# A change to a kernel

A Trainium2 kernel in raw Bass. Each change is traced through the code before it is run; then its result is given, and at the end why.

## The inputs

The reference program's inputs, by name, type and shape:

~~~text
x: float32 [1250, 512]
src: int32 [20000]
dst: int32 [20000]
edge_weight: float32 [20000]
L0_gnn_W1: float32 [512, 512]
L0_gnn_b1: float32 [512]
L0_gnn_W2: float32 [512, 512]
L0_gnn_b2: float32 [512]
L0_gnn_W_ih: float32 [1536, 512]
L0_gnn_W_hh: float32 [1536, 512]
L0_gnn_b_ih: float32 [1536]
L0_gnn_b_hh: float32 [1536]
L0_gnn_W_fc: float32 [512, 512]
L0_gnn_b_fc: float32 [512]
L1_gnn_W1: float32 [512, 512]
L1_gnn_b1: float32 [512]
L1_gnn_gamma: float32 [512]
L1_gnn_beta: float32 [512]
L1_gnn_W2: float32 [512, 512]
L1_gnn_b2: float32 [512]
L2_gnn_gate_W: float32 [512, 4]
L2_gnn_gate_b: float32 [4]
L2_gnn_Wl: float32 [4, 2, 512, 512]
L2_gnn_bl: float32 [4, 2, 512]
L2_gnn_Wr: float32 [4, 2, 512, 512]
L3_gnn_W: float32 [512, 512]
~~~

## The kernel

This version passes the check below. Parts that the changes do not touch are left out, as marked.

~~~python
from contextlib import ExitStack
import concourse.bass as bass
from concourse import mybir
ACT = mybir.ActivationFunctionType
ALU = mybir.AluOpType
AX = mybir.AxisListType
F32 = mybir.dt.float32
F16 = mybir.dt.float16
BF16 = mybir.dt.bfloat16
I32 = mybir.dt.int32
N, D, E = 1250, 512, 20000
P = 128
NP, NT = 125, 10
KT = D // P
EP, ET = 125, 160
EH = ET // 2
WD = 25
NW = N // WD
RING = 4
NCH = [(0, 417), (417, 834), (834, 1250)]
NE = 4
LN_EPS = 1e-5
HS = 4096.0
ROUND = 1.5 * 2.0 ** 24
GMAX = ET * (NW + 1)
WSLOT = KT * D
def layout(nc, io):
    ctx = ExitStack()
    with ctx:
        def sb(name, shape, dt=F32):
            return ctx.enter_context(nc.sbuf_tensor(name, shape, dt))
        def sem(name):
            return ctx.enter_context(nc.semaphore(name))
# ... lines 34 to 36 left out
        r1 = sb("r1", [P, KT, N])
        r2 = sb("r2", [P, KT, N])
        hn = sb("hn", [P, NT, D])
        ws = sb("ws", [P, 2 * WSLOT])
        psum = ctx.enter_context(nc.psum_tensor("psum", [P, 8, 512], F32))
# ... lines 42 to 45 left out
        inv_row = big[:, tail:tail + N]
        invdeg_row = big[:, tail + N:tail + 2 * N]
        l1_bias = big[:, tail:tail + D]
        hn_f = hn[:].rearrange("p t d -> p (t d)")
        r2_f = r2[:].rearrange("p k n -> p (k n)")
        fc_bias = r2_f[:, 4400:4400 + D]
        def weight(ap):
            return ap.rearrange("p (k n) -> p k n", k=KT)
        def wslot(i):
            return weight(ws[:, i * WSLOT:(i + 1) * WSLOT])
        w_fc = weight(hn_f[:, 0:WSLOT])
# ... lines 57 to 59 left out
        at = 4 * WSLOT
        agg_x = [big[:, tail:tail + N], big[:, tail + N:tail + 2 * N], adj[:, at:at + N], adj[:, at + N:at + 2 * N]]
        l2_bias = adj[:, at + 2 * N:at + 2 * N + D]
        at += 2 * N + D
        l2_tmp = [adj[0:NP, at + i * D:at + (i + 1) * D] for i in range(2)]
        iota16 = r2_f[:, 0:625].bitcast(F16)
        src_hot = r2_f[:, 625:625 * (1 + RING)].bitcast(BF16)
        dst_hot = r2_f[:, 3125:3125 + RING * 50].bitcast(BF16)
        zero_b = r2_f[:, 3400:3400 + 250].bitcast(BF16)
        e_stage = hn_f[:, 0:750].rearrange("p (a h e) -> p a h e", a=3, h=2)
        e_int = hn_f[:, 750:1250].bitcast(I32).rearrange("p (a h e) -> p a h e", a=2, h=2)
        e_col = hn_f[:, 1250:1250 + 3 * ET].rearrange("p (a t) -> p a t", a=3)
        e_src, e_dst, e_w = e_col[:, 0], e_col[:, 1], e_col[:, 2]
        w_part = hn_f[:, 1730:2370].rearrange("p (t a) -> p t a", a=4)
        w_bf = hn_f[:, 2370:2450].bitcast(BF16)
        w_res = hn_f[:, 2610:2610 + 2 * ET].rearrange("p (a t) -> p a t", a=2)
        t_lim = hn_f[0:EH, 2930:2934].rearrange("p (a h) -> p a h", a=2)
        w_lim = hn_f[:, 2934:2936]
        tile_no = hn_f[:, 2936:2936 + 2 * ET].rearrange("p (a t) -> p a t", a=2)
        hit = hn_f[:, 3256:3416]
        hit_b = hn_f[:, 3416:3416 + ET]
        span = hn_f[:, 3576:3578]
        row = hn_f[0:1, 3578:3578 + 6 * NW].rearrange("p (a w) -> p a w", a=6)
        cparts = [a.rearrange("p (t c) -> p t c", t=NT) for a in (hn_f[:, 3880:4630], r2_f[:, 3650:4400])]
        ident = sb("ident", [P, P])
        ones = sb("ones", [P, P])
        bounds = sb("bounds", [1, 5, NW], I32)
        inv_col = sb("inv_col", [P, NT])
# ... lines 88 to 111 left out
        minus_half = sb("minus_half", [P, 1])
        ebias = sb("ebias", [P, KT])
        warm = sb("warm", [P, 1])
        d_cnt = nc.dram_tensor("edge_counts", [NT, NP, N], F32, kind="Internal").ap()
        d_wt = nc.dram_tensor("edge_weights", [NT, NP, N], F32, kind="Internal").ap()
        d_adj = nc.dram_tensor("adj_rows", [NT, NP, N], F32, kind="Internal").ap()
        d_invdeg = nc.dram_tensor("invdeg", [NP, N], F32, kind="Internal").ap()
        sems = {}
        def s(name):
            if name not in sems:
                sems[name] = sem(name)
            return sems[name]
        block = ctx.enter_context(nc.Block())
        def w_rows(dst_ap, src):
            return dst_ap, src.rearrange("(k p) n -> p k n", p=P)
        def tiles(ap):
            return ap.rearrange("t p n -> p t n")
        @block.sync
        def _(sp):
            for a, name in enumerate(("src", "dst")):
                sp.dma_start(e_int[0:EH, a], io[name].rearrange("(h q e) -> q h e", h=2, e=EP)).then_inc(s("edges_in"), 16)
            sp.dma_start(e_stage[0:EH, 2], io["edge_weight"].rearrange("(h q e) -> q h e", h=2, e=EP)).then_inc(s("edges_in"), 16)
            sp.dma_start(r1[:], io["xT"].rearrange("(k p) n -> p k n", p=P)).then_inc(s("xcols_in"), 16)
            sp.dma_start(*w_rows(wslot(0), io["W1"])).then_inc(s("w1_in"), 16)
            sp.dma_start(*w_rows(wslot(1), io["W2"])).then_inc(s("w2_in"), 16)
            sp.dma_start(bcol[:], io["bcol"]).then_inc(s("small_in"), 16)
            sp.dma_start(gate_w[:], io["gate_W"].rearrange("(k p) e -> p k e", p=P)).then_inc(s("small_in"), 16)
            sp.dma_start(gate_b[:], io["gate_b"].partition_broadcast(P)).then_inc(s("small_in"), 16)
            sp.dma_start(xr[0:NP], io["x"].rearrange("(t p) d -> p t d", p=NP)).then_inc(s("x_in"), 16)
            sp.dma_start(fc_bias, io["b_fc"].partition_broadcast(P)).then_inc(s("bfc_in"), 16)
            sp.wait_ge(s("win_counts"), NW)
            for h in range(2):
                half = slice(5 * h, 5 * h + 5)
                sp.dma_start(tiles(d_cnt[half]), adj_v[0:NP, half]).then_inc(s(f"cnt_out{h}"), 16)
            sp.wait_ge(s("win_weights"), NW + 2)
            sp.dma_start(tiles(d_wt), wt_v[0:NP]).then_inc(s("wt_out"), 16)
            sp.wait_ge(s("invdeg_ready"), 1)
            sp.dma_start(d_invdeg, invdeg_row[0:NP]).then_inc(s("invdeg_out"), 16)
            sp.wait_ge(s("tr_stored"), 3 * NT)
            sp.dma_start(tiles(d_adj), wt_v[0:NP]).then_inc(s("adj_out"), 16)
            sp.wait_ge(s("h2_done"), NT)
            for g, place in enumerate((weight(whh[0]), weight(whh[1]), wslot(1))):
                sp.dma_start(*w_rows(place, io["W_hhT"][:, g * D:(g + 1) * D])).then_inc(s("whh_in"), 16)
            sp.wait_ge(s("whh_split"), 2)
            sp.dma_start(*w_rows(wslot(0), io["W_ihT"][:, 0:D])).then_inc(s("wih_in0"), 16)
            sp.wait_ge(s("whh_split"), 3)
            sp.dma_start(*w_rows(wslot(1), io["W_ihT"][:, D:2 * D])).then_inc(s("wih_in1"), 16)
            sp.wait_ge(s("conv2_done"), 12)
            sp.dma_start(*w_rows(w_fc, io["W_fc"])).then_inc(s("wfc_in"), 16)
            sp.wait_ge(s("adj_out"), 16)
            sp.dma_start(adj_v[0:NP], tiles(d_adj)).then_inc(s("adj_in"), 16)
            sp.wait_ge(s("pre_done"), 12)
            sp.dma_start(*w_rows(wslot(0), io["W_ihT"][:, 2 * D:3 * D])).then_inc(s("wih_in2"), 16)
            sp.wait_ge(s("pre_done"), 36)
            sp.dma_start(*w_rows(wslot(0), io["l1_W1"])).then_inc(s("l1w1_in"), 16)
            sp.dma_start(*w_rows(wslot(1), io["l1_W2"])).then_inc(s("l1w2_in"), 16)
            for c in range(2):
                sp.wait_ge(s(f"gru_put{c}"), N + 1)
            sp.dma_start(l1_bias, io["l1_b1"].partition_broadcast(P)).then_inc(s("l1b1_in"), 16)
            sp.dma_start(invdeg_row[0:NP], d_invdeg).then_inc(s("invdeg_in"), 16)
            sp.wait_ge(s("cnt_out0"), 16)
            sp.wait_ge(s("cnt_out1"), 16)
            sp.dma_start(wt_v[0:NP], tiles(d_cnt)).then_inc(s("cnt_in"), 16)
            sp.wait_ge(s("l1h1_stored"), NT)
            sp.dma_start(l1_bias, io["l1_b2"].partition_broadcast(P)).then_inc(s("l1b2_in"), 16)
            sp.wait_ge(s("l1out_done"), NT)
            with sp.Fori(0, NE) as e:
                sp.wait_ge(s("layer1_done"), e * 12)
                for m, name in enumerate(("Wl0", "Wr0")):
                    sp.dma_start(l2w[m], io[name][bass.ds(e, 1)].rearrange("e (k p) n -> p (e k) n", p=P)).then_inc(s("ew0_in"), 16)
                sp.wait_ge(s("eout_stored"), e * NT)
                sp.dma_start(l2_bias, io["bl1"][bass.ds(e, 1)].rearrange("e d -> (e d)").partition_broadcast(P)).then_inc(s("eb_in"), 16)
                for m, name in enumerate(("Wl1", "Wr1")):
                    sp.dma_start(l2w[2 + m], io[name][bass.ds(e, 1)].rearrange("e (k p) n -> p (e k) n", p=P)).then_inc(s("ew1_in"), 16)
            sp.dma_start(*w_rows(wslot(0), io["l3_W"])).then_inc(s("l3w_in"), 16)
            sp.wait_ge(s("eadd"), NE * NT)
            sp.wait_ge(s("wt_out"), 16)
            sp.dma_start(adj_v[0:NP], tiles(d_wt)).then_inc(s("wt_in"), 16)
            for t in range(NT):
                sp.wait_ge(s("final_ln"), t + 1)
                sp.dma_start(io["out"][t * NP:(t + 1) * NP], xr[0:NP, t]).then_inc(s("out_stored"), 16)
            sp.wait_ge(s("out_stored"), 16 * NT)
        @block.gpsimd
        def _(pool):
            pool.memset(ident[:], 0.0).then_inc(s("ident0"), 1)
            pool.memset(ones[:], 1.0).then_inc(s("const"), 1)
            pool.memset(zero_b, 0.0).then_inc(s("const"), 1)
            pool.memset(minus_half[:], -0.5).then_inc(s("const"), 1)
            pool.memset(big[:, N * 12:], 0.0).then_inc(s("const"), 1)
            pool.wait_ge(s("ident0"), 1)
            pool.affine_select(out=ident[:], in_=ident[:], compare_op=ALU.not_equal, fill=1.0, base=0,
                               pattern=[[-1, P]], channel_multiplier=1).then_inc(s("const"), 1)
            small = dict(allow_small_or_imprecise_dtypes=True)
            pool.iota(iota16, [[1, N]], base=0, channel_multiplier=0, **small).then_inc(s("const"), 1)
            pool.iota(tile_no[:, 0], [[1, ET]], base=1, channel_multiplier=0, **small).then_inc(s("const"), 1)
            pool.iota(tile_no[:, 1], [[-1, ET]], base=ET, channel_multiplier=0, **small).then_inc(s("const"), 1)
            pool.iota(w_lim, [[WD, 2]], base=0, channel_multiplier=WD, **small).then_inc(s("const"), 1)
            pool.sem_inc(s("win_weights"), 2)
            with pool.Fori(0, NW // 2) as i:
                for u in range(2):
                    w = 2 * i + u
                    c = cparts[u][0:NP]
                    pool.wait_ge(s("parts_ready"), w + 1)
                    pool.tensor_tensor(c[:, :, 0:WD], c[:, :, 0:WD], c[:, :, WD:2 * WD], ALU.add).then_inc(s("parts_half"), 1)
                    pool.wait_ge(s("parts_half"), w + 1)
                    pool.tensor_tensor(c[:, :, 0:WD], c[:, :, 0:WD], c[:, :, 2 * WD:3 * WD], ALU.add).then_inc(s("parts_sum"), 1)
                    pool.wait_ge(s("parts_sum"), w + 1)
                    pool.tensor_copy(wt_v[0:NP, :, bass.ds(w * WD, WD)], c[:, :, 0:WD]).then_inc(s("win_weights"), 1)
            for c, (n0, n1) in enumerate(NCH):
                pool.wait_ge(s("deg1"), c + 1)
                pool.tensor_tensor(inv_row[:, n0:n1], inv_row[:, n0:n1], minus_half[:, 0:1].to_broadcast([P, n1 - n0]), ALU.pow).then_inc(s("inv_ready"), 1)
            pool.wait_ge(s("wmax_part"), 1)
            pool.partition_all_reduce(wmax[:, 7:8], wmax[:, 6:7], P, bass.bass_isa.ReduceOp.max).then_inc(s("wmax_all"), 1)
            for c in range(2):
                pool.sem_inc(s(f"gru_kept{c}"), 2)
            with pool.Fori(0, N // 2) as i:
                for u in range(2):
                    t = 2 * i + u
                    for c in range(2):
                        pool.wait_ge(s(f"gru_upd{c}"), t + 1)
                        pool.tensor_copy(r1[:, 2 * c:2 * c + 2, bass.ds(t, 1)], upd[:, 1 - u, c, 2:14:7]).then_inc(s(f"gru_kept{c}"), 1)
            for n in range(4 * NT + KT):
                p = slice(0, P) if NT <= n < NT + KT else slice(0, NP)
                pool.wait_ge(s("var"), n + 1)
                pool.tensor_tensor(mv[p, 2:3], mv[p, 2:3], minus_half[p, 0:1], ALU.pow).then_inc(s("root"), 1)
        @block.tensor
        def _(pe):
            mm = nc.tensor.matmul
            def out_rows(i, bank0, done, stored, base=0):
                if i >= 4:
                    pe.wait_ge(s(stored), base + i - 3)
                return psum[:, bank0 + i % 4]
            def rows_product(name, bank0, cols, w, base=0, before=None):
                for t in range(NT):
                    if before:
                        before(t)
                    o = out_rows(t, bank0, None, f"{name}_stored", base)
                    for k in range(KT):
                        m = mm(o[0:NP], cols[:, k, t * NP:(t + 1) * NP], w[:, k], start=(k == 0), stop=(k == KT - 1))
                    m.then_inc(s(f"{name}_done"), 1)
            def agg_cols(name, bank0, rows, mat):
                i = 0
                for f in range(KT):
                    for n0, n1 in NCH:
                        o = out_rows(i, bank0, None, f"{name}_stored")
                        for t in range(NT):
                            m = mm(o[:, 0:n1 - n0], rows[0:NP, t, f * P:(f + 1) * P], mat[0:NP, t, n0:n1],
                                   start=(t == 0), stop=(t == NT - 1))
                        m.then_inc(s(f"{name}_done"), 1)
                        i += 1
            def turn(name, t, bank0):
                pe.wait_ge(s(f"{name}_ln"), t + 1)
                if t >= 4:
                    pe.wait_ge(s(f"{name}_turned"), t - 3)
                for k in range(KT):
                    m = nc.tensor.transpose(psum[:, bank0 + t % 4, k * NP:(k + 1) * NP], xr[0:NP, t, k * P:(k + 1) * P], ident[0:NP, 0:NP])
                m.then_inc(s(f"{name}_turn"), 1)
            pe.wait_ge(s("const"), 9)
            pe.wait_ge(s("edges_f"), 1)
            for a in range(3):
                for h in range(2):
                    m = nc.tensor.transpose(psum[0:EP, a, h * EH:(h + 1) * EH], e_stage[0:EH, a, h], ident[0:EH, 0:EH])
            m.then_inc(s("edges_turn"), 1)
            pe.wait_ge(s("limits"), 1)
            for a in range(2):
                for h in range(2):
                    m = mm(psum[0:NW, 3, a * ET + h * EH:a * ET + (h + 1) * EH], t_lim[:, a, h:h + 1].to_broadcast([EH, NW]), ident[0:EH, 0:EH],
                           start=True, stop=True, skip_group_check=True)
            m.then_inc(s("limits_all"), 1)
            pe.wait_ge(s("span"), 1)
            for a in range(2):
                m = mm(psum[0:1, 4, a * NW:(a + 1) * NW], span[0:NW, a:a + 1], ident[0:NW, 0:NW], start=True, stop=True, skip_group_check=True)
            m.then_inc(s("span_row"), 1)
            pe.wait_ge(s("bounds"), 1)
            with pe.Fori(0, NW // 2) as i:
                for u in range(2):
                    w = 2 * i + u
                    blocks = pe.value_load(bounds[0:1, 2, bass.ds(w, 1)], min_val=1, max_val=ET)
                    before = pe.value_load(bounds[0:1, 4, bass.ds(w, 1)], min_val=0, max_val=GMAX)
                    pe.wait_ge(s("win_read"), w + 1)
                    for b in range(2):
                        mm(psum[0:NP, 2 * u + b, 0:500], zero_b[0:NP, 0:NP], zero_b[0:NP], start=True, stop=False, skip_group_check=True)
                    with pe.Fori(0, blocks) as j:
                        g = before + j
                        slot = pe.snap(g % RING)
                        pe.wait_ge(s("hot_ready"), g + 1)
                        for t in range(NT):
                            m = mm(psum[0:NP, 2 * u + t // 5, (t % 5) * 100:(t % 5) * 100 + 100],
                                   src_hot[0:EP, bass.ds(slot * N + t * NP, NP)], dst_hot[0:EP, bass.ds(slot * 100, 100)],
                                   start=False, stop=False, skip_group_check=True)
                        m.then_inc(s("hot_used"), 1)
                    for b in range(2):
                        m = mm(psum[0:NP, 2 * u + b, 0:1], zero_b[0:NP, 0:NP], zero_b[0:NP, 0:1], start=False, stop=True, skip_group_check=True)
                    m.then_inc(s("win_done"), 1)
            pe.wait_ge(s("win_counts"), NW)
            for c, (n0, n1) in enumerate(NCH):
                for t in range(NT):
                    m = mm(psum[:, 4 + c, 0:n1 - n0], ones[0:NP], adj_v[0:NP, t, n0:n1], start=(t == 0), stop=(t == NT - 1))
                m.then_inc(s("deg"), 1)
            pe.wait_ge(s("xcols_in"), 16)
            pe.wait_ge(s("w1_in"), 16)
            pe.wait_ge(s("win_read"), NW + 2)
            rows_product("h1", 0, r1, wslot(0))
            pe.wait_ge(s("inv_ready"), 3)
            for t in range(NT):
                m = mm(psum[0:NP, 7, t:t + 1], inv_row[0:1, t * NP:(t + 1) * NP], ones[0:1, 0:1], start=True, stop=True, skip_group_check=True)
            m.then_inc(s("inv_col_done"), 1)
            pe.wait_ge(s("h1_stored"), NT)
            pe.wait_ge(s("norm"), NT)
            agg_cols("conv1", 4, hn, adj_v)
            for d in range(NT):
                for q in range(3):
                    n = 3 * d + q
# ... lines 325 to 348 left out
            def gru_gate(u, c, kc, g):
                for j in range(2):
                    at = (4 if g == 2 else 3) * j
                    for k in range(2):
                        for part in range(2):
                            m = mm(psum[:, 4 * c + g, at:at + 2], whh16[g][:, part, 2 * kc + k, (2 * c + j) * P:(2 * c + j + 1) * P],
                                   h16[:, u, kc, k], start=(kc == 0 and j == 0 and k == 0 and part == 0),
                                   stop=(kc == 1 and k == 1 and part == 1), skip_group_check=True)
                return m
# ... lines 358 to 449 left out
        def _(act):
            def take_cols(name, bank0, dst, func, bias=None, base=0, bias_at=None):
                i = 0
                for f in range(KT):
                    for n0, n1 in NCH:
                        act.wait_ge(s(f"{name}_done"), base + i + 1)
                        o = psum[:, bank0 + i % 4, 0:n1 - n0]
                        to = dst[f][:, n0:n1] if isinstance(dst, list) else dst[:, f, n0:n1]
# ... lines 458 to 462 left out
                        i += 1
            def take_rows(name, bank0, base=0):
                for t in range(NT):
                    act.wait_ge(s(f"{name}_done"), base + t + 1)
                    nc.scalar.copy(hn[0:NP, t], psum[0:NP, bank0 + t % 4]).then_inc(s(f"{name}_stored"), 1)
            def take_turned(name, bank0):
                for t in range(NT):
                    act.wait_ge(s(f"{name}_turn"), t + 1)
                    nc.scalar.copy(r2[:, :, t * NP:(t + 1) * NP], psum[:, bank0 + t % 4, 0:4 * NP].rearrange("p (k n) -> p k n", k=KT)).then_inc(s(f"{name}_turned"), 1)
            act.sem_inc(s("win_read"), 2)
            with act.Fori(0, NW // 2) as i:
                for u in range(2):
                    w = 2 * i + u
                    acc = psum[0:NP, 2 * u:2 * u + 2, 0:500].rearrange("p b (t c) -> p b t c", c=100)
                    act.wait_ge(s("win_done"), w + 1)
                    nc.scalar.copy(adj_v[0:NP, :, bass.ds(w * WD, WD)].rearrange("p (b t) c -> p b t c", b=2), acc[:, :, :, 0:WD]).then_inc(s("win_counts"), 1)
                    act.wait_ge(s("win_weights"), w + 1)
                    nc.scalar.copy(cparts[u][0:NP].rearrange("p (b t) c -> p b t c", b=2), acc[:, :, :, WD:4 * WD]).then_inc(s("parts_ready"), 1)
                    act.wait_ge(s("parts_ready"), w + 1)
                    act.sem_inc(s("win_read"), 1)
            act.wait_ge(s("win_weights"), NW + 2)
            take_rows("h1", 0)
            act.wait_ge(s("small_in"), 48)
# ... lines 486 to 491 left out
            def put(t, c, g):
                columns = psum[:, 4 * c + 2, 3:8:4] if g == 2 else psum[:, 4 * c + g, 2:6:3]
                return nc.scalar.copy(columns, big[:, bass.ds(t * 12 + c * 6 + 2 * g, 2)])
# ... lines 495 to 501 left out
                    def gate_r(c):
                        act.wait_ge(s(f"gru_r_sum{c}"), t + 1)
                        nc.scalar.activation(mul_n[:, c, 3:8:4], sum_rz[:, c, 0, 2:6:3], ACT.Sigmoid).then_inc(s(f"gru_r{c}"), 1)
                    def gate_z(c):
                        act.wait_ge(s(f"gru_z_sum{c}"), t + 1)
                        nc.scalar.activation(upd_mul[:, c, 2:14:7], sum_rz[:, c, 1, 2:6:3], ACT.Sigmoid).then_inc(s(f"gru_z{c}"), 1)
                    def gate_n(c):
                        act.wait_ge(s(f"gru_n_sum{c}"), t + 1)
                        nc.scalar.activation(upd_add[:, c, 0:14:7], sum_n[:, c, 3:8:4], ACT.Tanh).then_inc(s(f"gru_n{c}"), 1)
# ... lines 511 to 524 left out
            for f in range(KT):
                act.wait_ge(s("bn_ready"), f + 1)
                nc.scalar.activation(r1[:, f], r1[:, f], ACT.Relu, scale=bnc[:, 0, f:f + 1], bias=bnc[:, 1, f:f + 1]).then_inc(s("l1norm"), 1)
            take_turned("l1out", 4)
            act.wait_ge(s("gate_in"), 1)
# ... lines 530 to 532 left out
            with act.Fori(0, NE // 2) as ei:
                for u in range(2):
                    e = 2 * ei + u
                    b0, b1 = (0, 4) if u == 0 else (4, 0)
                    nc.scalar.copy(ebias[:], blc[:, bass.ds(e * KT, KT)]).then_inc(s("ebias"), 1)
                    act.wait_ge(s("ebias"), e + 1)
                    i = 0
# ... lines 540 to 549 left out
        def _(dve):
            v = nc.vector
            linked, roots = [0], [0]
            def link(ins):
                linked[0] += 1
                ins.then_inc(s("dve_link"), 1)
                dve.wait_ge(s("dve_link"), linked[0])
            def ln_rows(t, name):
                x = xr[0:NP, t]
                link(v.bn_stats(stat[0:NP, 0], x))
                link(v.bn_aggr(mv[0:NP, 0:2], stat[0:NP, 0]))
                roots[0] += 1
                v.tensor_scalar(mv[0:NP, 2:3], mv[0:NP, 1:2], LN_EPS, None, ALU.add).then_inc(s("var"), 1)
                dve.wait_ge(s("root"), roots[0])
                v.tensor_scalar(x, x, mv[0:NP, 0:1], mv[0:NP, 2:3], ALU.subtract, ALU.mult).then_inc(s(name), 1)
            dve.wait_ge(s("edges_in"), 48)
            link(v.tensor_copy(e_stage[0:EH, 0:2], e_int[0:EH]))
            dve.sem_inc(s("edges_f"), 1)
            link(v.tensor_reduce(t_lim[:, 0], e_stage[0:EH, 1], AX.X, ALU.min))
            link(v.tensor_reduce(t_lim[:, 1], e_stage[0:EH, 1], AX.X, ALU.max))
            dve.sem_inc(s("limits"), 1)
            dve.wait_ge(s("edges_turn"), 1)
            link(v.tensor_copy(e_col[0:EP], psum[0:EP, 0:3, 0:ET]))
            link(v.memset(w_part[0:EP, :, 0], 1.0))
            rest = e_w
            for a in range(3):
                link(v.tensor_copy(w_bf[0:EP], rest[0:EP]))
                link(v.tensor_copy(w_part[0:EP, :, a + 1], w_bf[0:EP]))
                if a < 2:
                    link(v.tensor_tensor(w_res[0:EP, a], rest[0:EP], w_bf[0:EP], ALU.subtract))
                    rest = w_res[:, a]
            dve.wait_ge(s("const"), 9)
            dve.wait_ge(s("limits_all"), 1)
            link(v.tensor_scalar(hit[0:NW], psum[0:NW, 3, 0:ET], w_lim[0:NW, 1:2], None, ALU.is_lt))
            link(v.scalar_tensor_tensor(out=hit_b[0:NW], in0=psum[0:NW, 3, ET:2 * ET], scalar=w_lim[0:NW, 0:1], in1=hit[0:NW], op0=ALU.is_ge, op1=ALU.mult))
            for a in range(2):
                link(v.tensor_tensor(hit[0:NW], hit_b[0:NW], tile_no[0:NW, a], ALU.mult))
                link(v.tensor_reduce(span[0:NW, a:a + 1], hit[0:NW], AX.X, ALU.max))
            dve.sem_inc(s("span"), 1)
            dve.wait_ge(s("span_row"), 1)
            last, first, count, total, before = (row[:, a] for a in range(5))
            link(v.tensor_scalar(first, psum[0:1, 4, NW:2 * NW], -1.0, float(ET), ALU.mult, ALU.add))
            link(v.tensor_scalar(first, first, float(ET - 1), None, ALU.min))
            link(v.tensor_copy(last, psum[0:1, 4, 0:NW]))
            link(v.scalar_tensor_tensor(out=last, in0=first, scalar=1.0, in1=last, op0=ALU.add, op1=ALU.max))
            link(v.tensor_tensor(count, last, first, ALU.subtract))
            link(v.tensor_tensor_scan(total, ones[0:1, 0:NW], count, 0.0, ALU.mult, ALU.add))
            link(v.tensor_tensor(before, total, count, ALU.subtract))
            offset = row[:, 5]
            link(v.tensor_scalar(before, before, float(ET), None, ALU.add))
            link(v.tensor_tensor(offset, before, first, ALU.subtract))
            for a, val in enumerate((first, last, count, offset, before)):
                link(v.tensor_copy(bounds[:, a], val))
            dve.sem_inc(s("bounds"), 1)
            dve.sem_inc(s("hot_used"), RING + ET)
            dve.sem_inc(s("hot_ready"), ET)
            with dve.Fori(0, NW) as w:
                tile0 = dve.value_load(bounds[0:1, 0, bass.ds(w, 1)], min_val=0, max_val=ET - 1)
                end = dve.value_load(bounds[0:1, 1, bass.ds(w, 1)], min_val=1, max_val=ET)
                offset = dve.value_load(bounds[0:1, 3, bass.ds(w, 1)], min_val=0, max_val=GMAX)
                with dve.Fori(tile0, end) as tile:
                    g = offset + tile
                    slot = dve.snap(g % RING)
                    dve.wait_ge(s("hot_used"), g + 1)
                    v.tensor_scalar(src_hot[0:EP, bass.ds(slot * N, N)], iota16[0:EP], e_src[0:EP, bass.ds(tile, 1)], None, ALU.is_equal)
                    v.scalar_tensor_tensor(
                        out=dst_hot[0:EP, bass.ds(slot * 100, 100)].rearrange("p (a c) -> p a c", a=4),
                        in0=iota16[0:EP, bass.ds(w * WD, WD)].unsqueeze(1).broadcast_to([EP, 4, WD]), scalar=e_dst[0:EP, bass.ds(tile, 1)],
                        in1=w_part[0:EP, bass.ds(tile, 1), :].rearrange("p t a -> p (t a)").unsqueeze(2).broadcast_to([EP, 4, WD]),
                        op0=ALU.is_equal, op1=ALU.mult).then_inc(s("hot_ready"), 1)
            dve.wait_ge(s("x_in"), 16)
            dve.wait_ge(s("bfc_in"), 16)
            link(v.tensor_tensor(xr[0:NP], xr[0:NP], fc_bias[0:NP].unsqueeze(1).broadcast_to([NP, NT, D]), ALU.add))
            dve.sem_inc(s("fc_bias_used"), 1)
            for c, (n0, n1) in enumerate(NCH):
                dve.wait_ge(s("deg"), c + 1)
                v.tensor_scalar(inv_row[:, n0:n1], psum[:, 4 + c, 0:n1 - n0], 1.0, None, ALU.add).then_inc(s("deg1"), 1)
                link(v.tensor_scalar(invdeg_row[:, n0:n1], psum[:, 4 + c, 0:n1 - n0], 1.0, None, ALU.max))
            link(v.reciprocal(invdeg_row, invdeg_row))
            dve.sem_inc(s("invdeg_ready"), 1)
            dve.wait_ge(s("inv_col_done"), 1)
            link(v.tensor_copy(inv_col[0:NP], psum[0:NP, 7, 0:NT]))
            for t in range(NT):
                dve.wait_ge(s(f"cnt_out{t // 5}"), 16)
                diag = adj_v[0:NP, t, t * NP:(t + 1) * NP]
                link(v.tensor_tensor(diag, diag, ident[0:NP, 0:NP], ALU.add))
                v.scalar_tensor_tensor(out=adj_v[0:NP, t], in0=adj_v[0:NP, t], scalar=inv_col[0:NP, t:t + 1], in1=inv_row[0:NP],
                                       op0=ALU.mult, op1=ALU.mult).then_inc(s("norm"), 1)
            dve.wait_ge(s("wt_out"), 16)
            for d in range(NT):
# ... lines 640 to 662 left out
            def split(g, source):
                flat = whh[g].bitcast(F16)
                hi, lo = flat[:, 0:WSLOT], flat[:, WSLOT:2 * WSLOT]
                sc = scw[:, 1:2] if g == 1 else scw[:, 0:1]
                link(v.tensor_scalar(hi, source, sc, None, ALU.mult))
                link(v.scalar_tensor_tensor(out=lo, in0=source, scalar=sc, in1=hi, op0=ALU.mult, op1=ALU.subtract))
                dve.sem_inc(s("whh_split"), 1)
# ... lines 670 to 681 left out
            for g in range(3):
                for j in range(KT):
                    for n0, n1 in NCH:
                        dve.wait_ge(s("pre_done"), i + 1)
                        q = (j // 2) * 6 + g * 2 + j % 2
                        v.tensor_scalar(pi_v[:, n0:n1, q], psum[:, 4 + i % 4, 0:n1 - n0], -1.0 if g == 1 else 1.0,
                                        pbias[:, 4 * g + j:4 * g + j + 1], ALU.mult, ALU.add).then_inc(s("pre_stored"), 1)
                        i += 1
            dve.wait_ge(s("pre_stored"), 36)
# ... lines 691 to 715 left out
            def sevens(ap):
                return ap.rearrange("p (j a) -> p j a", a=7)
            def scan_rz(t, c, g):
                dve.wait_ge(s(f"gru_{'rz'[g]}_mm{c}"), t + 1)
                v.tensor_tensor_scan(sum_rz[:, c, g], mul_rz[:], psum[:, 4 * c + g, 0:6], 0.0, ALU.mult, ALU.add).then_inc(s(f"gru_{'rz'[g]}_sum{c}"), 1)
            def scan_n(t, c):
                dve.wait_ge(s(f"gru_n_mm{c}"), t + 1)
                dve.wait_ge(s(f"gru_r{c}"), t + 1)
                v.tensor_tensor_scan(sum_n[:, c], mul_n[:, c], psum[:, 4 * c + 2, 0:8], 0.0, ALU.mult, ALU.add).then_inc(s(f"gru_n_sum{c}"), 1)
            def update(t, u, c):
                dve.wait_ge(s(f"gru_kept{c}"), t + 1)
                dve.wait_ge(s(f"gru_fresh{c}"), t + 1)
                for gate in "zn" if c == 0 else "nz":
                    dve.wait_ge(s(f"gru_{gate}{c}"), t + 1)
                v.tensor_tensor_scan(upd[:, 1 - u, c], upd_mul[:, c], upd_add[:, c], 0.0, ALU.mult, ALU.add).then_inc(s(f"gru_upd{c}"), 1)
            def parts(t, u, c):
                dve.wait_ge(s(f"gru_upd{c}"), t + 1)
                new = sevens(upd[:, 1 - u, c])
                v.tensor_tensor(h16[:, 1 - u, c], new[:, :, 3:6:2], new[:, :, 5:7], ALU.subtract).then_inc(s(f"gru_state{c}"), 1)
                v.tensor_tensor(sevens(upd_add[:, c])[:, :, 1:3], new[:, :, 2:3].broadcast_to([P, 2, 2]), signs_v, ALU.mult).then_inc(s(f"gru_fresh{c}"), 1)
            with dve.Fori(0, N // 2) as i:
                for u in range(2):
# ... lines 738 to 748 left out
            for t in range(NT):
                dve.wait_ge(s("fc_done"), t + 1)
                v.tensor_tensor(xr[0:NP, t], psum[0:NP, 4 + t % 4], xr[0:NP, t], ALU.add).then_inc(s("fc_stored"), 1)
                dve.wait_ge(s("fc_stored"), t + 1)
                ln_rows(t, "fc_ln")
            dve.wait_ge(s("l1b1_in"), 16)
            for t in range(NT):
                dve.wait_ge(s("l1h1_done"), t + 1)
                v.tensor_tensor(hn[0:NP, t], psum[0:NP, 4 + t % 4], l1_bias[0:NP], ALU.add).then_inc(s("l1h1_stored"), 1)
            dve.wait_ge(s("cnt_in"), 16)
            dve.wait_ge(s("invdeg_in"), 16)
            for t in range(NT):
                v.tensor_tensor(wt_v[0:NP, t], wt_v[0:NP, t], invdeg_row[0:NP], ALU.mult).then_inc(s("mean_ready"), 1)
            for f in range(KT):
                for c, (n0, n1) in enumerate(NCH):
# ... lines 764 to 766 left out
                roots[0] += 1
                v.tensor_scalar(mv[:, 2:3], mv[:, 1:2], 1e-5, None, ALU.add).then_inc(s("var"), 1)
                dve.wait_ge(s("root"), roots[0])
                link(v.tensor_tensor(bnc[:, 0, f:f + 1], mv[:, 2:3], gamc[:, f:f + 1], ALU.mult))
# ... lines 771 to 774 left out
            for t in range(NT):
                dve.wait_ge(s("l1h2_done"), t + 1)
                v.tensor_tensor(hn[0:NP, t], psum[0:NP, 4 + t % 4], l1_bias[0:NP], ALU.add).then_inc(s("l1h2_stored"), 1)
            for t in range(NT):
                dve.wait_ge(s("l1out_done"), t + 1)
                v.tensor_tensor(xr[0:NP, t], psum[0:NP, t % 4], xr[0:NP, t], ALU.add).then_inc(s("l1out_stored"), 1)
                dve.wait_ge(s("l1out_stored"), t + 1)
                ln_rows(t, "l1out_ln")
# ... lines 783 to 801 left out
            with dve.Fori(0, NE // 2) as ei:
                for u in range(2):
# ... lines 804 to 806 left out
                    for t in range(NT):
                        tmp = l2_tmp[t % 2]
                        dve.wait_ge(s("eout_done"), e * NT + t + 1)
                        v.tensor_tensor(tmp, psum[0:NP, b0 + t % 4], l2_bias[0:NP], ALU.add).then_inc(s("eout_stored"), 1)
                        dve.wait_ge(s("eout_stored"), e * NT + t + 1)
                        v.tensor_scalar(tmp, tmp, 0.0, gsel[0:NP, bass.ds(e, 1), t:t + 1].rearrange("p a t -> p (a t)"), ALU.max, ALU.mult).then_inc(s("eweighted"), 1)
# ... lines 813 to 823 left out
def kernel(**inputs):
# ... lines 825 to 828 left out
    def cols(x):
        return x.reshape(-1, P).T
# ... lines 831 to 843 left out
    io = {k[3:]: nc.dram_tensor(k, x.shape, mybir.dt.from_np(x.dtype), kind="ExternalInput").ap() for k, x in arrays.items()}
    io["out"] = nc.dram_tensor("out", (N, D), F32, kind="ExternalOutput").ap()
# ... lines 846 to 849 left out
~~~

## The check

Each version is built for the chip and then run in the instruction-level simulator with its race detector on. The run must end, and the outputs must be finite and agree with the reference within bounds. A version can fail by a data race, a semaphore race, a deadlock, NaN or inf, wrong values, a read of memory that it has not written, or a refusal by the build. The simulator fills memory that was never written with NaN and refuses most reads of bytes that still belong to an earlier tile.

## Change 1, to the kernel above

~~~diff
--- before.py
+++ after.py
@@ -16,13 +16,11 @@
 EH = ET // 2
 WD = 25
 NW = N // WD
-RING = 4
 NCH = [(0, 417), (417, 834), (834, 1250)]
 NE = 4
 LN_EPS = 1e-5
 HS = 4096.0
 ROUND = 1.5 * 2.0 ** 24
-GMAX = ET * (NW + 1)
 WSLOT = KT * D
 def layout(nc, io):
     ctx = ExitStack()
@@ -63,8 +61,8 @@
         at += 2 * N + D
         l2_tmp = [adj[0:NP, at + i * D:at + (i + 1) * D] for i in range(2)]
         iota16 = r2_f[:, 0:625].bitcast(F16)
-        src_hot = r2_f[:, 625:625 * (1 + RING)].bitcast(BF16)
-        dst_hot = r2_f[:, 3125:3125 + RING * 50].bitcast(BF16)
+        src_hot = r2_f[:, 625:625 * 3].bitcast(BF16).rearrange("p (h n) -> p h n", h=2)
+        dst_hot = r2_f[:, 3125:3225].bitcast(BF16).rearrange("p (h n) -> p h n", h=2)
         zero_b = r2_f[:, 3400:3400 + 250].bitcast(BF16)
         e_stage = hn_f[:, 0:750].rearrange("p (a h e) -> p a h e", a=3, h=2)
         e_int = hn_f[:, 750:1250].bitcast(I32).rearrange("p (a h e) -> p a h e", a=2, h=2)
@@ -73,11 +71,11 @@
         w_part = hn_f[:, 1730:2370].rearrange("p (t a) -> p t a", a=4)
         w_bf = hn_f[:, 2370:2450].bitcast(BF16)
         w_res = hn_f[:, 2610:2610 + 2 * ET].rearrange("p (a t) -> p a t", a=2)
-        t_lim = hn_f[0:EH, 2930:2934].rearrange("p (a h) -> p a h", a=2)
+        p_lim = hn_f[0:EH, 2930:2932]
         w_lim = hn_f[:, 2934:2936]
-        tile_no = hn_f[:, 2936:2936 + 2 * ET].rearrange("p (a t) -> p a t", a=2)
-        hit = hn_f[:, 3256:3416]
-        hit_b = hn_f[:, 3416:3416 + ET]
+        pair_no = hn_f[:, 2936:2936 + 2 * EH].rearrange("p (a t) -> p a t", a=2)
+        hit = hn_f[:, 3256:3256 + EH]
+        hit_b = hn_f[:, 3416:3416 + EH]
         span = hn_f[:, 3576:3578]
         row = hn_f[0:1, 3578:3578 + 6 * NW].rearrange("p (a w) -> p a w", a=6)
         cparts = [a.rearrange("p (t c) -> p t c", t=NT) for a in (hn_f[:, 3880:4630], r2_f[:, 3650:4400])]
@@ -129,8 +127,8 @@
         @block.sync
         def _(sp):
             for a, name in enumerate(("src", "dst")):
-                sp.dma_start(e_int[0:EH, a], io[name].rearrange("(h q e) -> q h e", h=2, e=EP)).then_inc(s("edges_in"), 16)
-            sp.dma_start(e_stage[0:EH, 2], io["edge_weight"].rearrange("(h q e) -> q h e", h=2, e=EP)).then_inc(s("edges_in"), 16)
+                sp.dma_start(e_int[0:EH, a], io[name].rearrange("(q h e) -> q h e", h=2, e=EP)).then_inc(s("edges_in"), 16)
+            sp.dma_start(e_stage[0:EH, 2], io["edge_weight"].rearrange("(q h e) -> q h e", h=2, e=EP)).then_inc(s("edges_in"), 16)
             sp.dma_start(r1[:], io["xT"].rearrange("(k p) n -> p k n", p=P)).then_inc(s("xcols_in"), 16)
             sp.dma_start(*w_rows(wslot(0), io["W1"])).then_inc(s("w1_in"), 16)
             sp.dma_start(*w_rows(wslot(1), io["W2"])).then_inc(s("w2_in"), 16)
@@ -203,8 +201,8 @@
                                pattern=[[-1, P]], channel_multiplier=1).then_inc(s("const"), 1)
             small = dict(allow_small_or_imprecise_dtypes=True)
             pool.iota(iota16, [[1, N]], base=0, channel_multiplier=0, **small).then_inc(s("const"), 1)
-            pool.iota(tile_no[:, 0], [[1, ET]], base=1, channel_multiplier=0, **small).then_inc(s("const"), 1)
-            pool.iota(tile_no[:, 1], [[-1, ET]], base=ET, channel_multiplier=0, **small).then_inc(s("const"), 1)
+            pool.iota(pair_no[:, 0], [[1, EH]], base=1, channel_multiplier=0, **small).then_inc(s("const"), 1)
+            pool.iota(pair_no[:, 1], [[-1, EH]], base=EH, channel_multiplier=0, **small).then_inc(s("const"), 1)
             pool.iota(w_lim, [[WD, 2]], base=0, channel_multiplier=WD, **small).then_inc(s("const"), 1)
             pool.sem_inc(s("win_weights"), 2)
             with pool.Fori(0, NW // 2) as i:
@@ -217,9 +215,8 @@
                     pool.tensor_tensor(c[:, :, 0:WD], c[:, :, 0:WD], c[:, :, 2 * WD:3 * WD], ALU.add).then_inc(s("parts_sum"), 1)
                     pool.wait_ge(s("parts_sum"), w + 1)
                     pool.tensor_copy(wt_v[0:NP, :, bass.ds(w * WD, WD)], c[:, :, 0:WD]).then_inc(s("win_weights"), 1)
-            for c, (n0, n1) in enumerate(NCH):
-                pool.wait_ge(s("deg1"), c + 1)
-                pool.tensor_tensor(inv_row[:, n0:n1], inv_row[:, n0:n1], minus_half[:, 0:1].to_broadcast([P, n1 - n0]), ALU.pow).then_inc(s("inv_ready"), 1)
+            pool.wait_ge(s("deg1_col"), 1)
+            pool.tensor_tensor(inv_col[0:NP], inv_col[0:NP], minus_half[0:NP, 0:1].to_broadcast([NP, NT]), ALU.pow).then_inc(s("inv_col_ready"), 1)
             pool.wait_ge(s("wmax_part"), 1)
             pool.partition_all_reduce(wmax[:, 7:8], wmax[:, 6:7], P, bass.bass_isa.ReduceOp.max).then_inc(s("wmax_all"), 1)
             for c in range(2):
@@ -274,9 +271,8 @@
             m.then_inc(s("edges_turn"), 1)
             pe.wait_ge(s("limits"), 1)
             for a in range(2):
-                for h in range(2):
-                    m = mm(psum[0:NW, 3, a * ET + h * EH:a * ET + (h + 1) * EH], t_lim[:, a, h:h + 1].to_broadcast([EH, NW]), ident[0:EH, 0:EH],
-                           start=True, stop=True, skip_group_check=True)
+                m = mm(psum[0:NW, 3, a * EH:(a + 1) * EH], p_lim[:, a:a + 1].to_broadcast([EH, NW]), ident[0:EH, 0:EH],
+                       start=True, stop=True, skip_group_check=True)
             m.then_inc(s("limits_all"), 1)
             pe.wait_ge(s("span"), 1)
             for a in range(2):
@@ -286,20 +282,19 @@
             with pe.Fori(0, NW // 2) as i:
                 for u in range(2):
                     w = 2 * i + u
-                    blocks = pe.value_load(bounds[0:1, 2, bass.ds(w, 1)], min_val=1, max_val=ET)
-                    before = pe.value_load(bounds[0:1, 4, bass.ds(w, 1)], min_val=0, max_val=GMAX)
+                    blocks = pe.value_load(bounds[0:1, 2, bass.ds(w, 1)], min_val=1, max_val=EH)
+                    before = pe.value_load(bounds[0:1, 4, bass.ds(w, 1)], min_val=0, max_val=EH * (NW + 1))
                     pe.wait_ge(s("win_read"), w + 1)
                     for b in range(2):
                         mm(psum[0:NP, 2 * u + b, 0:500], zero_b[0:NP, 0:NP], zero_b[0:NP], start=True, stop=False, skip_group_check=True)
                     with pe.Fori(0, blocks) as j:
                         g = before + j
-                        slot = pe.snap(g % RING)
-                        pe.wait_ge(s("hot_ready"), g + 1)
-                        for t in range(NT):
-                            m = mm(psum[0:NP, 2 * u + t // 5, (t % 5) * 100:(t % 5) * 100 + 100],
-                                   src_hot[0:EP, bass.ds(slot * N + t * NP, NP)], dst_hot[0:EP, bass.ds(slot * 100, 100)],
-                                   start=False, stop=False, skip_group_check=True)
-                        m.then_inc(s("hot_used"), 1)
+                        for h in range(2):
+                            pe.wait_ge(s(f"hot_ready{h}"), g + 1)
+                            for t in range(NT):
+                                m = mm(psum[0:NP, 2 * u + t // 5, (t % 5) * 100:(t % 5) * 100 + 100],
+                                       src_hot[0:EP, h, t * NP:(t + 1) * NP], dst_hot[0:EP, h], start=False, stop=False, skip_group_check=True)
+                            m.then_inc(s(f"hot_used{h}"), 1)
                     for b in range(2):
                         m = mm(psum[0:NP, 2 * u + b, 0:1], zero_b[0:NP, 0:NP], zero_b[0:NP, 0:1], start=False, stop=True, skip_group_check=True)
                     m.then_inc(s("win_done"), 1)
@@ -311,11 +306,18 @@
             pe.wait_ge(s("xcols_in"), 16)
             pe.wait_ge(s("w1_in"), 16)
             pe.wait_ge(s("win_read"), NW + 2)
-            rows_product("h1", 0, r1, wslot(0))
-            pe.wait_ge(s("inv_ready"), 3)
+            pe.wait_ge(s("deg1"), 3)
             for t in range(NT):
                 m = mm(psum[0:NP, 7, t:t + 1], inv_row[0:1, t * NP:(t + 1) * NP], ones[0:1, 0:1], start=True, stop=True, skip_group_check=True)
-            m.then_inc(s("inv_col_done"), 1)
+            m.then_inc(s("deg1_turn"), 1)
+            def inv_everywhere(h1_tile):
+                if h1_tile == 2:
+                    pe.wait_ge(s("inv_col_ready"), 1)
+                    for t in range(NT):
+                        m = mm(psum[:, 4 + t // 4, (t % 4) * NP:(t % 4 + 1) * NP], inv_col[0:NP, t:t + 1].to_broadcast([NP, P]), ident[0:NP, 0:NP],
+                               start=True, stop=True, skip_group_check=True)
+                    m.then_inc(s("inv_rows"), 1)
+            rows_product("h1", 0, r1, wslot(0), before=inv_everywhere)
             pe.wait_ge(s("h1_stored"), NT)
             pe.wait_ge(s("norm"), NT)
             agg_cols("conv1", 4, hn, adj_v)
@@ -565,8 +567,9 @@
             dve.wait_ge(s("edges_in"), 48)
             link(v.tensor_copy(e_stage[0:EH, 0:2], e_int[0:EH]))
             dve.sem_inc(s("edges_f"), 1)
-            link(v.tensor_reduce(t_lim[:, 0], e_stage[0:EH, 1], AX.X, ALU.min))
-            link(v.tensor_reduce(t_lim[:, 1], e_stage[0:EH, 1], AX.X, ALU.max))
+            pair_dst = e_stage[0:EH, 1].rearrange("p h e -> p (h e)")
+            link(v.tensor_reduce(p_lim[:, 0:1], pair_dst, AX.X, ALU.min))
+            link(v.tensor_reduce(p_lim[:, 1:2], pair_dst, AX.X, ALU.max))
             dve.sem_inc(s("limits"), 1)
             dve.wait_ge(s("edges_turn"), 1)
             link(v.tensor_copy(e_col[0:EP], psum[0:EP, 0:3, 0:ET]))
@@ -580,43 +583,44 @@
                     rest = w_res[:, a]
             dve.wait_ge(s("const"), 9)
             dve.wait_ge(s("limits_all"), 1)
-            link(v.tensor_scalar(hit[0:NW], psum[0:NW, 3, 0:ET], w_lim[0:NW, 1:2], None, ALU.is_lt))
-            link(v.scalar_tensor_tensor(out=hit_b[0:NW], in0=psum[0:NW, 3, ET:2 * ET], scalar=w_lim[0:NW, 0:1], in1=hit[0:NW], op0=ALU.is_ge, op1=ALU.mult))
+            link(v.tensor_scalar(hit[0:NW], psum[0:NW, 3, 0:EH], w_lim[0:NW, 1:2], None, ALU.is_lt))
+            link(v.scalar_tensor_tensor(out=hit_b[0:NW], in0=psum[0:NW, 3, EH:2 * EH], scalar=w_lim[0:NW, 0:1], in1=hit[0:NW], op0=ALU.is_ge, op1=ALU.mult))
             for a in range(2):
-                link(v.tensor_tensor(hit[0:NW], hit_b[0:NW], tile_no[0:NW, a], ALU.mult))
+                link(v.tensor_tensor(hit[0:NW], hit_b[0:NW], pair_no[0:NW, a], ALU.mult))
                 link(v.tensor_reduce(span[0:NW, a:a + 1], hit[0:NW], AX.X, ALU.max))
             dve.sem_inc(s("span"), 1)
             dve.wait_ge(s("span_row"), 1)
             last, first, count, total, before = (row[:, a] for a in range(5))
-            link(v.tensor_scalar(first, psum[0:1, 4, NW:2 * NW], -1.0, float(ET), ALU.mult, ALU.add))
-            link(v.tensor_scalar(first, first, float(ET - 1), None, ALU.min))
+            link(v.tensor_scalar(first, psum[0:1, 4, NW:2 * NW], -1.0, float(EH), ALU.mult, ALU.add))
+            link(v.tensor_scalar(first, first, float(EH - 1), None, ALU.min))
             link(v.tensor_copy(last, psum[0:1, 4, 0:NW]))
             link(v.scalar_tensor_tensor(out=last, in0=first, scalar=1.0, in1=last, op0=ALU.add, op1=ALU.max))
             link(v.tensor_tensor(count, last, first, ALU.subtract))
             link(v.tensor_tensor_scan(total, ones[0:1, 0:NW], count, 0.0, ALU.mult, ALU.add))
             link(v.tensor_tensor(before, total, count, ALU.subtract))
             offset = row[:, 5]
-            link(v.tensor_scalar(before, before, float(ET), None, ALU.add))
+            link(v.tensor_scalar(before, before, float(EH), None, ALU.add))
             link(v.tensor_tensor(offset, before, first, ALU.subtract))
             for a, val in enumerate((first, last, count, offset, before)):
                 link(v.tensor_copy(bounds[:, a], val))
             dve.sem_inc(s("bounds"), 1)
-            dve.sem_inc(s("hot_used"), RING + ET)
-            dve.sem_inc(s("hot_ready"), ET)
+            for h in range(2):
+                dve.sem_inc(s(f"hot_used{h}"), EH + 1)
+                dve.sem_inc(s(f"hot_ready{h}"), EH)
             with dve.Fori(0, NW) as w:
-                tile0 = dve.value_load(bounds[0:1, 0, bass.ds(w, 1)], min_val=0, max_val=ET - 1)
-                end = dve.value_load(bounds[0:1, 1, bass.ds(w, 1)], min_val=1, max_val=ET)
-                offset = dve.value_load(bounds[0:1, 3, bass.ds(w, 1)], min_val=0, max_val=GMAX)
-                with dve.Fori(tile0, end) as tile:
-                    g = offset + tile
-                    slot = dve.snap(g % RING)
-                    dve.wait_ge(s("hot_used"), g + 1)
-                    v.tensor_scalar(src_hot[0:EP, bass.ds(slot * N, N)], iota16[0:EP], e_src[0:EP, bass.ds(tile, 1)], None, ALU.is_equal)
-                    v.scalar_tensor_tensor(
-                        out=dst_hot[0:EP, bass.ds(slot * 100, 100)].rearrange("p (a c) -> p a c", a=4),
-                        in0=iota16[0:EP, bass.ds(w * WD, WD)].unsqueeze(1).broadcast_to([EP, 4, WD]), scalar=e_dst[0:EP, bass.ds(tile, 1)],
-                        in1=w_part[0:EP, bass.ds(tile, 1), :].rearrange("p t a -> p (t a)").unsqueeze(2).broadcast_to([EP, 4, WD]),
-                        op0=ALU.is_equal, op1=ALU.mult).then_inc(s("hot_ready"), 1)
+                first = dve.value_load(bounds[0:1, 0, bass.ds(w, 1)], min_val=0, max_val=EH - 1)
+                end = dve.value_load(bounds[0:1, 1, bass.ds(w, 1)], min_val=1, max_val=EH)
+                offset = dve.value_load(bounds[0:1, 3, bass.ds(w, 1)], min_val=0, max_val=EH * (NW + 1))
+                with dve.Fori(first, end) as pair:
+                    for h in range(2):
+                        column = pair + h * EH
+                        dve.wait_ge(s(f"hot_used{h}"), offset + pair + 1)
+                        v.tensor_scalar(src_hot[0:EP, h], iota16[0:EP], e_src[0:EP, bass.ds(column, 1)], None, ALU.is_equal)
+                        v.scalar_tensor_tensor(
+                            out=dst_hot[0:EP, h].rearrange("p (a c) -> p a c", a=4),
+                            in0=iota16[0:EP, bass.ds(w * WD, WD)].unsqueeze(1).broadcast_to([EP, 4, WD]), scalar=e_dst[0:EP, bass.ds(column, 1)],
+                            in1=w_part[0:EP, bass.ds(column, 1), :].rearrange("p t a -> p (t a)").unsqueeze(2).broadcast_to([EP, 4, WD]),
+                            op0=ALU.is_equal, op1=ALU.mult).then_inc(s(f"hot_ready{h}"), 1)
             dve.wait_ge(s("x_in"), 16)
             dve.wait_ge(s("bfc_in"), 16)
             link(v.tensor_tensor(xr[0:NP], xr[0:NP], fc_bias[0:NP].unsqueeze(1).broadcast_to([NP, NT, D]), ALU.add))
@@ -624,11 +628,16 @@
             for c, (n0, n1) in enumerate(NCH):
                 dve.wait_ge(s("deg"), c + 1)
                 v.tensor_scalar(inv_row[:, n0:n1], psum[:, 4 + c, 0:n1 - n0], 1.0, None, ALU.add).then_inc(s("deg1"), 1)
-                link(v.tensor_scalar(invdeg_row[:, n0:n1], psum[:, 4 + c, 0:n1 - n0], 1.0, None, ALU.max))
+                v.tensor_scalar(invdeg_row[:, n0:n1], psum[:, 4 + c, 0:n1 - n0], 1.0, None, ALU.max).then_inc(s("deg_max"), 1)
+            dve.wait_ge(s("deg1_turn"), 1)
+            v.tensor_copy(inv_col[0:NP], psum[0:NP, 7, 0:NT]).then_inc(s("deg1_col"), 1)
+            dve.wait_ge(s("deg_max"), 3)
             link(v.reciprocal(invdeg_row, invdeg_row))
             dve.sem_inc(s("invdeg_ready"), 1)
-            dve.wait_ge(s("inv_col_done"), 1)
-            link(v.tensor_copy(inv_col[0:NP], psum[0:NP, 7, 0:NT]))
+            dve.wait_ge(s("inv_rows"), 1)
+            for b in range(3):
+                n0, n1 = 4 * NP * b, min(4 * NP * (b + 1), N)
+                link(v.tensor_copy(inv_row[:, n0:n1], psum[:, 4 + b, 0:n1 - n0]))
             for t in range(NT):
                 dve.wait_ge(s(f"cnt_out{t // 5}"), 16)
                 diag = adj_v[0:NP, t, t * NP:(t + 1) * NP]
~~~

### Trace

1. Hunks in order.
 - RING and GMAX go. src_hot becomes two bf16 halves of 1250 columns and dst_hot two of 100.
 - t_lim becomes p_lim [80, 2]. tile_no becomes pair_no [2, 80]. hit and hit_b become 80 wide.
 - Edge loads change from "(h q e)" to "(q h e)".
 - gpsimd: the iotas shrink. The pow moves from inv_row (waiting on deg1) to inv_col (waiting on deg1_col, giving inv_col_ready).
 - PE: limits in bank 3. The window loop uses hot_ready0/1 and hot_used0/1. After deg there is a turn into bank 7 (deg1_turn), then at h1 tile 2 ten matmuls into banks 4 to 6 (inv_rows).
 - DVE: pair limits, bounds with EH, and the pair loop. Then deg_max, deg1_col, and inv_row copied back from PSUM.

2. Views. Columns 625:1875 are 1250 fp32 words, 2500 bf16, 2 x 1250. Columns 3125:3225 give 200 bf16, 2 x 100. Half 1 starts 2500 and 200 bytes in, both multiples of 4. The new ranges lie inside the old ones, so no neighbour is touched.

3. Does the new edge order reach the right columns? Row q of e_stage holds tiles 2q and 2q+1. The transposes put half h at `psum[0:EP, a, h * EH:(h + 1) * EH]`, so column h*80+q is tile 2q+h. The DVE reads `column = pair + h * EH`: pair 0 gives 0 and 80, pair 40 gives 40 and 120, pair 79 gives 79 and 159. Source, destination and weight share this order, and each edge appears once.

4. Limits. `pair_dst` is 250 contiguous values of one partition. The min goes to p_lim column 0 and the max to column 1, each through link before `limits`. The matmul has K=80, M=50, N=80, output columns 0:80 and 80:160 of bank 3. Each is a lone start=True product, so the second clearing the bank's bits leaves the first one's data alone. DVE reads 0:EH for min < upper bound and EH:2*EH for max >= lower bound. The column meanings match.

5. Bounds. pair_no[0] is 1..80, so its max is last pair + 1. pair_no[1] is 80..1, and 80 minus its max is the first pair. An empty window gives first = min(80, 79) = 79 and last = max(80, 0) = 80, one harmless pair. before starts at 80, so offset = before - first is at least 1. Even 80 pairs in each of 50 windows keeps before at or below 80*50, under 80*51. The ranges hold.

6. Handshake, first trips. hot_used{h} starts at 81 and hot_ready{h} at 80. Pair number 0 has g=80: DVE waits hot_used >= 81 and passes, then raises hot_ready to 81, and PE waits 81. Pair number 1 waits hot_used >= 82, met only after PE's ten matmuls on that half. At number 60, g=140: DVE waits 141 = 81+60. For the last one, PE's wait is met by DVE's final increment. PE counts `before + j` and DVE `offset + pair`, the same g.

7. Does the increment on the second DVE instruction cover src_hot? The Trainium skill's PSUM page calls the VectorE queue strict FIFO, and the TensorE page has matmuls completing in program order. hot_ready on the later DVE instruction follows the src_hot write, and hot_used on the tenth matmul follows the other nine. `bounds` is raised before the sem_inc of 80, but PE needs at least 81, which only a real tile supplies.

8. Degree part, new bytes. DVE writes deg+1 to inv_row with deg1. PE waits `s("deg1"), 3`, then turns ten pieces of 125 into `psum[0:NP, 7, t:t+1]`. Bank 7 has no other user here. DVE waits deg1_turn and copies to inv_col with deg1_col. Pool raises it in place to -0.5. The operands are SBUF and the base is at least 1, so the result is finite. PE waits inv_col_ready. Each matmul gives out[m, n] = inv_col[n, t] over K=125, M=128, N=125.

9. Column placement. t=0 goes to bank 4 column 0, t=5 to bank 5 column 125, t=9 to bank 6 column 125, ending at 250. DVE copies 0:500, 500:1000 and 1000:1250 from banks 4, 5, 6. Node 1249 is bank 6 column 249. Every cell read was written, and all 500 columns fit one bank.

10. Can PE overwrite bank 6 while DVE still takes its third max? deg1 reaching 3 does not cover that read. PE's write into banks 4 to 6 waits on inv_col_ready, which needs deg1_col. That increment belongs to a DVE copy queued behind all three max instructions in the FIFO. The only PE writes before it go to bank 7 and the h1 banks 0 and 1, apart from bank 6.

11. The max instructions lost their links. `dve.wait_ge(s("deg_max"), 3)` stands before the reciprocal, so its same-engine read is covered. The two instructions of each chunk write different rows. d_invdeg's store still waits for invdeg_ready, after the linked reciprocal.

12. inv_row overwritten while PE still reads it? The copy waits inv_rows, raised by a matmul after the turns on PE. The norm loop reads inv_col as changed by Pool. Pool's write precedes inv_col_ready, which precedes inv_rows, which DVE waited for. The inv_row copies are linked before use.

13. Is there a cycle? PE: deg, deg1, turn, h1 tiles 0 and 1, inv_col_ready. DVE: deg, deg1, deg1_turn, deg1_col, then inv_rows. Pool reaches deg1_col after the windows, which PE finished before. No edge returns. ACT takes tiles 0 and 1 in banks 0 and 1 independently, and the wait at tile 2 precedes the first use of h1_stored at tile 4. conv1 writes banks 4 onward after norm reaches NT, so after DVE's copies.

14. Removed names. inv_ready's printed waiter and inv_col_done's printed waiter both leave with their increments; hot_ready and hot_used likewise. Ranges left out carry no hunk. const still counts nine increments.

15. Weighing: the riskiest new access is the PE write into banks 4 to 6 against the last `deg_max` read. It is closed by `pe.wait_ge(s("inv_col_ready"), 1)` through deg1_col and the FIFO. The single-buffered halves close by their counts. No fault was found, so the forecast is a pass; the remaining doubt is a stale name in an omitted line, or how strictly the detector judges the FIFO link.

Verdict before the run: it passes the check (chance of passing: 90 in 100).

### Result

The version passed the check.

## Why change 1 passed

A near version failed with a data race:

~~~text
RaceCondition: Single-core race (core 0)
WRITE(r2) without proper synchronization with prior op READ(r2) which is DVE instruction #82, but this WRITE is only synchronized with DVE instructions through #78.
[cut]
~~~

From that version to this one:

~~~diff
--- before.py
+++ after.py
@@ -64,5 +64,4 @@
         src_hot = r2_f[:, 625:625 * 3].bitcast(BF16).rearrange("p (h n) -> p h n", h=2)
         dst_hot = r2_f[:, 3125:3225].bitcast(BF16).rearrange("p (h n) -> p h n", h=2)
-        win_iota = r2_f[:, 3225:3240].bitcast(F16)[:, 0:WD]
         zero_b = r2_f[:, 3400:3400 + 250].bitcast(BF16)
         e_stage = hn_f[:, 0:750].rearrange("p (a h e) -> p a h e", a=3, h=2)
@@ -613,6 +612,4 @@
                 end = dve.value_load(bounds[0:1, 1, bass.ds(w, 1)], min_val=1, max_val=EH)
                 offset = dve.value_load(bounds[0:1, 3, bass.ds(w, 1)], min_val=0, max_val=EH * (NW + 1))
-                v.tensor_copy(win_iota[0:EP], iota16[0:EP, bass.ds(w * WD, WD)]).then_inc(s("win_iota"), 1)
-                dve.wait_ge(s("win_iota"), w + 1)
                 with dve.Fori(first, end) as pair:
                     for h in range(2):
@@ -622,5 +619,5 @@
                         v.scalar_tensor_tensor(
                             out=dst_hot[0:EP, h].rearrange("p (a c) -> p a c", a=4),
-                            in0=win_iota[0:EP].unsqueeze(1).broadcast_to([EP, 4, WD]), scalar=e_dst[0:EP, bass.ds(column, 1)],
+                            in0=iota16[0:EP, bass.ds(w * WD, WD)].unsqueeze(1).broadcast_to([EP, 4, WD]), scalar=e_dst[0:EP, bass.ds(column, 1)],
                             in1=w_part[0:EP, bass.ds(column, 1), :].rearrange("p t a -> p (t a)").unsqueeze(2).broadcast_to([EP, 4, WD]),
                             op0=ALU.is_equal, op1=ALU.mult).then_inc(s(f"hot_ready{h}"), 1)
~~~

The easiest place to break is the reuse of `src_hot[0:EP, h]` and `dst_hot[0:EP, h]`, since each half has only one buffer. `dve.wait_ge(s(f"hot_used{h}"), offset + pair + 1)` guards the rewrite. PE raises that count on the tenth matmul, after waiting for `hot_ready{h}`, so it orders both PE's reads and the earlier DVE accesses. The count runs on across windows.

The near version added another rewritten buffer in `r2`, `win_iota`. Each window rewrote it by `tensor_copy`, before any `hot_used` wait of that window. The wait after the copy, `dve.wait_ge(s("win_iota"), w + 1)`, orders the copy before its readers only. Nothing awaited the previous window's last `scalar_tensor_tensor`, which read `win_iota`.

The message calls this a WRITE(r2) after an unsynchronized DVE READ(r2), #82. Likely #82 is the `h` = 1 product of a window's last pair. Each pair issues four DVE compute instructions, so #78 would be the earlier copy if the window has one pair, or the previous pair's `h` = 1 product, which the `hot_used1` wait covers, if it has more. The message does not tell which. The rule comes from the message: in the checker, DVE issue order alone does not order a write after a DVE read.

The passing version reads `iota16` directly, which nothing rewrites in this loop, so the hazard is gone. The bank 4 to 6 reuse holds through `deg1_col` and `inv_col_ready`.

On a chip. No chip run of this version is shown, and a pass in the simulator leaves that open.

The trace in hindsight. The forecast was right. Steps 6 and 7 decided it: `hot_used{h}` and `hot_ready{h}` close the single buffers, with 81 and 80 as starting counts, and step 10 closes the bank reuse. Step 6 ran pair numbers without marking a window boundary, where the near version broke; the counts do carry across it. Step 7 speaks of FIFO order only under a semaphore on a later DVE instruction, which the message's "through #78" fits. The result settles the closing doubts for the simulator: no stale name in an omitted line broke the run, and the detector accepted `deg1_col` as covering the earlier max reads. Step 14 rested partly on left-out lines.

To carry over. When a loop's buffering is changed, list every buffer rewritten per trip, at the outer loop too, and find the semaphore wait between its last read and the next write, or, where both are on DVE, a wait or an explicit drain.
